# A change to a kernel

A Trainium2 kernel in Tile for eight cores. Each change is traced through the code before it is run; then its result is given, and at the end why.

## The inputs

From the reference program:

~~~python
kernel_name = 'mk_vit_tower_cls_d1_tok_img768_r4_731d1c'
~~~

The reference program's inputs, by name, type and shape, before any split over the cores:

~~~text
x: bfloat16 [32, 64, 64, 3]
cls_tok: bfloat16 [1, 1, 192]
L0_tok_W0: bfloat16 [192, 192]
L0_tok_b0: bfloat16 [192]
L0_tok_W1: bfloat16 [768, 192]
L0_tok_b1: bfloat16 [192]
L0_tok_W2: bfloat16 [3072, 192]
L0_tok_b2: bfloat16 [192]
L0_attn_Wq: bfloat16 [192, 512]
L0_attn_Wk: bfloat16 [192, 512]
L0_attn_Wv: bfloat16 [192, 768]
L0_attn_Wrk: bfloat16 [32, 512]
L0_attn_r_w_bias: bfloat16 [8, 64]
L0_attn_r_r_bias: bfloat16 [8, 64]
L0_attn_Wo: bfloat16 [768, 192]
L0_attn_bo: bfloat16 [192]
L0_ffn_in_weight: bfloat16 [768, 192]
L0_ffn_in_bias: bfloat16 [768]
L0_ffn_out_weight: bfloat16 [768, 192]
~~~

## The kernel

This version passes the check below.

~~~python
import numpy as np
import ml_dtypes
from concourse import mybir
AF = mybir.ActivationFunctionType
ALU = mybir.AluOpType
AX = mybir.AxisListType
BF = mybir.dt.bfloat16
F32 = mybir.dt.float32
T = 85
NTOK = 340
HT = 170
EPS = 1e-5
def input_shard_spec():
    return {"x": (("core_a", "core_b", "hbm"), None, None, None)}
def _positional(pos):
    nb = 16
    pow_rate = np.exp(np.log(T + 1) / nb).astype(np.float32)
    widths = pow_rate ** np.arange(1, nb + 1, dtype=np.float32) - np.float32(1.0)
    emb = (widths[None, :] > np.abs(pos)[:, None]).astype(np.float32)
    return np.concatenate([emb, np.sign(pos)[:, None] * emb], axis=-1)
NBIG = 176
C_ID, C_BIG, C_MASK = 0, 128, 128 + NBIG
NCONST = 128 + NBIG + 88
def _consts():
    c = np.zeros((128, NCONST), np.float32)
    c[:, C_ID:C_ID + 128] = np.eye(128)
    for j in range(4):
        u = np.arange(NBIG, dtype=np.float32) - 84 - j
        c[j * 32:(j + 1) * 32, C_BIG:C_BIG + NBIG] = _positional(u).T
        c[j * 32:(j + 1) * 32, C_MASK:C_MASK + 88] = (np.arange(88) % 4 == j)[None, :]
    ind = np.zeros((4, 4, T), np.float32)
    ind[0, :, 1:65] = 1
    ind[1, :, 65:81] = 1
    ind[2, :, 81:85] = 1
    ind[3, :, 0] = 1
    return c.astype(ml_dtypes.bfloat16), ind.reshape(4, NTOK).astype(ml_dtypes.bfloat16)
def kernel(tc, ins, outs):
    nc = tc.nc
    A = {k: v[:] for k, v in ins.items()}
    out = outs[0][:]
    cn, ind_np = _consts()
    cdram = nc.inline_tensor(cn, name="consts")
    idram = nc.inline_tensor(ind_np, name="indic")
    mm, tr = nc.tensor.matmul, nc.tensor.transpose
    act, dve, pool = nc.scalar, nc.vector, nc.gpsimd
    with tc.sbuf_pool(name="w", bufs=1) as wp, tc.psum_pool(name="ps", bufs=4) as pp:
        cur = [0]
        def ps(dt=F32):
            return pp.tile([128, 512 if dt == F32 else 1024], dt, name=f"ps{cur[0]}", tag=f"ps{cur[0]}")
        def sb(shape, name, dt=BF):
            return wp.tile(shape, dt, name=name)
        x_sb = sb([32, 1536], "x_sb")
        nc.sync.dma_start(out=x_sb[:], in_=A["x"].flatten().rearrange("(p f) -> p f", p=32))
        cst = sb([128, NCONST], "cst")
        nc.scalar.dma_start(out=cst[:], in_=cdram[:])
        w0 = sb([96, 2, 192], "w0")
        nc.sync.dma_start(out=w0[:], in_=A["L0_tok_W0"].rearrange("(p e) d -> p e d", e=2))
        w1 = sb([96, 2, 4, 192], "w1")
        nc.sync.dma_start(out=w1[:], in_=A["L0_tok_W1"].rearrange("(r p e) d -> p r e d", r=2, e=4))
        rows = sb([4, 192], "rows")
        for i, nm in enumerate(("L0_tok_b0", "L0_tok_b1", "L0_tok_b2")):
            nc.gpsimd.dma_start(out=rows[i:i + 1, :], in_=A[nm].unsqueeze(0))
        nc.gpsimd.dma_start(out=rows[3:4, :], in_=A["cls_tok"][0])
        indc = sb([4, NTOK], "indc")
        nc.scalar.dma_start(out=indc[:], in_=idram[:])
        wq_raw = sb([96, 2, 512], "wq_raw")
        nc.sync.dma_start(out=wq_raw[:], in_=A["L0_attn_Wq"].rearrange("(e p) d -> p e d", e=2))
        wrk = sb([32, 512], "wrk")
        nc.sync.dma_start(out=wrk[:], in_=A["L0_attn_Wrk"])
        w2 = []
        for q in range(4):
            t = sb([96, 8, 192], f"w2_{q}")
            nc.sync.dma_start(out=t[:], in_=A["L0_tok_W2"][q * 768:(q + 1) * 768, :].rearrange("(p e) d -> p e d", e=8))
            w2.append(t)
        wqs = sb([97, 2, 512], "wqs")
        nc.gpsimd.dma_start(out=wqs[96:97, 1, :], in_=A["L0_attn_r_w_bias"].flatten().unsqueeze(0))
        rrb = sb([4, 128], "rrb")
        nc.gpsimd.dma_start(out=rrb[:], in_=A["L0_attn_r_r_bias"].rearrange("(c h) k -> c (h k)", c=4))
        wk = sb([96, 2, 512], "wk")
        nc.sync.dma_start(out=wk[:], in_=A["L0_attn_Wk"].rearrange("(e p) d -> p e d", e=2))
        wv = sb([96, 2, 768], "wv")
        nc.sync.dma_start(out=wv[:], in_=A["L0_attn_Wv"].rearrange("(e p) d -> p e d", e=2))
        win = sb([128, 6, 192], "win")
        nc.sync.dma_start(out=win[:], in_=A["L0_ffn_in_weight"].rearrange("(p j) d -> p j d", j=6))
        wo = sb([128, 6, 192], "wo")
        nc.sync.dma_start(out=wo[:], in_=A["L0_attn_Wo"].rearrange("(p j) d -> p j d", j=6))
        wout = sb([128, 6, 192], "wout")
        nc.sync.dma_start(out=wout[:], in_=A["L0_ffn_out_weight"].rearrange("(p j) d -> p j d", j=6))
        bo = sb([1, 192], "bo")
        nc.gpsimd.dma_start(out=bo[:], in_=A["L0_attn_bo"].unsqueeze(0))
        inb = sb([97, 768], "inb")
        nc.gpsimd.dma_start(out=inb[96:97, :], in_=A["L0_ffn_in_bias"].unsqueeze(0))
        ident = cst[:, C_ID:C_ID + 128]
        mask = cst[:, C_MASK:C_MASK + T]
        ones = sb([128, HT], "ones")
        dve.memset(ones[:], 1.0)
        cm = sb([96, 2, 96], "cm")
        dve.memset(cm[:, 1, :], -1.0)
        dve.tensor_scalar(cm[:, 0, :], cst[0:96, 0:96], 192.0, -1.0, ALU.mult, ALU.add)
        epsb = sb([128, 2], "epsb", F32)
        dve.memset(epsb[:, 0:1], EPS)
        dve.memset(epsb[:, 1:2], -float(np.log(192.0)))
        act.preload_act_table_set("natural_log_exp_and_others")
        gblk, xn, xn2, v = [], [], [], []
        for h in range(2):
            g = sb([128, 22, 4, 16], f"gblk{h}")
            pool.memset(g[:, 21], 0.0)
            gblk.append(g)
            a = sb([97, 2, HT], f"xn{h}")
            pool.memset(a[96:97, 1, :], 1.0)
            xn.append(a)
            a = sb([97, 2, HT], f"xn2{h}")
            pool.memset(a[96:97, 1, :], 1.0)
            xn2.append(a)
            vv = []
            for b in range(2):
                a = sb([T, 8, 97], f"v{h}{b}")
                pool.memset(a[:, :, 96:97], 1.0)
                vv.append(a)
            v.append(vv)
        warm = sb([128, 512], "warm")
        dve.memset(warm[:], 0.0)
        wps = ps()
        for i in range(9):
            mm(wps[:], warm[:, 0:128], warm[:], start=True, stop=True)
        xts = []
        for (E, NW) in ((2, 8), (4, 4), (8, 2)):
            xs = sb([32, NW, 8, 192 // NW], f"xs{E}")
            dve.tensor_copy(xs[:], x_sb[:].rearrange("q (ph nw c) -> q nw ph c", ph=8, nw=NW))
            xv = xs[:].rearrange("q nw ph c -> q nw (ph c)").rearrange("q nw (i e) -> q nw i e", e=E)
            p = ps(BF)
            for e in range(E):
                for nw in range(NW):
                    o = (e * NW + nw) * 32
                    tr(p[0:96, o:o + 32], xv[:, nw, :, e], ident[0:32, 0:32])
            t = sb([96, E, NW, 4, 8], f"xt{E}")
            dve.tensor_copy(t[:].rearrange("p e w b n -> p (e w b n)"), p[0:96, 0:512])
            xts.append(t)
        x8t, x16t, x32t = xts
        h1 = sb([96, 2, NTOK], "h1")
        pe_ = []
        for e in range(2):
            p = ps()
            d = slice(e * 96, (e + 1) * 96)
            tk = p[0:96, 0:NTOK].rearrange("p (b t) -> p b t", b=4)
            mm(p[0:96, 0:NTOK], rows[:, d], indc[:], start=True, stop=False, skip_group_check=True)
            o8 = tk[:, :, 1:65].rearrange("p b (n w) -> p b n w", n=8)
            for k in range(2):
                mm(o8, w0[:, k, d], x8t[:, k].rearrange("p w b n -> p b n w"), start=False, stop=False, skip_group_check=True)
            pe_.append((p, tk, d))
        for e in range(2):
            p, tk, d = pe_[e]
            o16 = tk[:, :, 65:81].rearrange("p b (n w) -> p b n w", n=4)
            for r in range(2):
                for k in range(4):
                    rhs = x16t[:, k].rearrange("p w b (n r) -> p r b n w", r=2)[:, r]
                    mm(o16, w1[:, r, k, d], rhs, start=False, stop=False, skip_group_check=True)
        cur[0] = 1
        dve.tensor_scalar_mul(wqs[0:96], wq_raw[:], 0.125)
        wqt = sb([128, 4, 193], "wqt")
        wrkt = sb([128, 4, 32], "wrkt")
        p = ps(BF)
        for c in range(4):
            for e in range(2):
                tr(p[:, c * 192 + e * 96:c * 192 + (e + 1) * 96], wqs[0:96, e, c * 128:(c + 1) * 128], ident[0:96, 0:96])
        tr(p[:, 768:772], rrb[:], ident[0:4, 0:4])
        for c in range(4):
            tr(p[:, 800 + c * 32:832 + c * 32], wrk[:, c * 128:(c + 1) * 128], ident[0:32, 0:32])
        dve.tensor_copy(wqt[:, :, 0:192], p[:, 0:768].rearrange("p (c d) -> p c d", c=4))
        dve.tensor_copy(wqt[:, :, 192], p[:, 768:772])
        dve.tensor_copy(wrkt[:].rearrange("p c f -> p (c f)"), p[:, 800:928])
        cw = sb([97, 2, 2, 4, 128], "cw")
        for par in range(2):
            rs = slice(par * 64, par * 64 + 64)
            for e in range(2):
                p = ps()
                M = 96 + e
                for hh in range(4):
                    mm(p[0:M, hh * 128:(hh + 1) * 128], wqt[rs, hh, e * 96:e * 96 + M],
                       wrkt[rs, hh, :].unsqueeze(1).to_broadcast([64, 4, 32]),
                       start=(hh == 0), stop=(hh == 3), skip_group_check=True)
                act.activation(cw[0:M, e, par].rearrange("p h f -> p (h f)"), p[0:M, 0:512], AF.Copy)
        for q in range(4):
            for e in range(2):
                p, tk, d = pe_[e]
                o32 = tk[:, :, 81:85].rearrange("p b (n w) -> p b n w", n=2)
                for k in range(8):
                    rhs = x32t[:, k].rearrange("p w b (n q) -> p q b n w", q=4)[:, q]
                    mm(o32, w2[q][:, k, d], rhs, start=False, stop=(q == 3 and k == 7), skip_group_check=True)
        for e in range(2):
            dve.tensor_copy(h1[:, e, :], pe_[e][0][0:96, 0:NTOK])
        wint = sb([97, 2, 6, 128], "wint")
        pool.tensor_copy(wint[96:97, 1].rearrange("o j p -> o p j"), inb[96:97, :].rearrange("o (p j) -> o p j", j=6))
        for e in range(2):
            p = ps(BF)
            for j in range(6):
                tr(p[0:96, j * 128:(j + 1) * 128], win[:, j, e * 96:(e + 1) * 96], ident)
            dve.tensor_copy(wint[0:96, e].rearrange("p j q -> p (j q)"), p[0:96, 0:768])
        def layernorm(src, dst, h):
            p = ps()
            for eo in range(2):
                for ei in range(2):
                    mm(p[0:96, eo * HT:(eo + 1) * HT], cm[:, 0 if ei == eo else 1, :], src[ei],
                       start=(eo == 0 and ei == 0), stop=(ei == 1), skip_group_check=True)
            sq = sb([96, 2 * HT], f"sq{h}_{dst.name}")
            act.activation(sq[:], p[0:96, 0:2 * HT], AF.Square)
            vp = ps()
            for e in range(2):
                mm(vp[0:96, 0:HT], ones[0:96, 0:96], sq[:, e * HT:(e + 1) * HT], start=(e == 0), stop=(e == 1))
            lnv = sb([96, HT], f"ln{h}_{dst.name}", F32)
            act.activation(lnv[:], vp[0:96, 0:HT], AF.Ln, bias=epsb[0:96, 0:1], scale=1.0 / 192.0 ** 3)
            rstd = sb([96, HT], f"rs{h}_{dst.name}", F32)
            act.activation(rstd[:], lnv[:], AF.Exp, bias=epsb[0:96, 1:2], scale=-0.5)
            dve.tensor_tensor(dst[0:96], p[0:96, 0:2 * HT].rearrange("p (e t) -> p e t", e=2),
                              rstd[:].unsqueeze(1).to_broadcast([96, 2, HT]), op=ALU.mult)
        fin = [sb([T, 2, 192], f"fin{h}") for h in range(2)]
        every = [sb([T, 8, 384], f"every{h}") for h in range(2)]
        h2s, ots = [], []
        def attention(h):
            cur[0] = h
            ts = slice(h * HT, (h + 1) * HT)
            xh = xn[h]
            layernorm([h1[:, 0, ts], h1[:, 1, ts]], xh, h)
            K = (96, 97)
            gb = gblk[h]
            for hh in range(4):
                p = ps()
                for par in range(2):
                    for e in range(2):
                        mm(p[:, par * HT:(par + 1) * HT],
                           cw[0:K[e], e, par, hh, :],
                           xh[0:K[e], e, :], start=(par == 0 and e == 0), stop=(e == 1), skip_group_check=True)
                o = gb[:].rearrange("p a j (b r c) -> p (a j) b r c", b=2, r=2)[:, 0:T, :, :, hh].rearrange("p t b r -> p r b t")
                dve.tensor_tensor(o, p[:, 0:2 * HT].rearrange("p (r b t) -> p r b t", r=2, b=2),
                                  mask.unsqueeze(1).unsqueeze(1).to_broadcast([128, 2, 2, T]), op=ALU.mult)
            qt = sb([128, 4, HT], f"qt{h}")
            kt = sb([128, 4, HT], f"kt{h}")
            for (w, dst, isq) in ((wqs, qt, True), (wk, kt, False)):
                for cp in range(2):
                    p = ps()
                    for c2 in range(2):
                        c = cp * 2 + c2
                        for e in range(2):
                            kk = K[e] if isq else 96
                            mm(p[:, c2 * HT:(c2 + 1) * HT], w[0:kk, e, c * 128:(c + 1) * 128], xh[0:kk, e, :],
                               start=(c2 == 0 and e == 0), stop=(e == 1), skip_group_check=True)
                    act.activation(dst[:, cp * 2:cp * 2 + 2, :].rearrange("p c t -> p (c t)"), p[:, 0:2 * HT], AF.Copy)
            relt = sb([T, 16, T], f"relt{h}")
            for g0 in range(0, 22, 8):
                g1 = min(22, g0 + 8)
                p = ps()
                for a in range(g0, g1):
                    mm(p[0:T, (a - g0) * 64:(a - g0 + 1) * 64], cst[:, C_BIG + 84 - 4 * a:C_BIG + 84 - 4 * a + T],
                       gb[:, a].rearrange("p j n -> p (j n)"), start=(a == g0), stop=(a == g1 - 1), skip_group_check=True)
                t0, t1 = 4 * g0, min(T, 4 * g1)
                dve.tensor_copy(relt[:, :, t0:t1], p[0:T, 0:(t1 - t0) * 16].rearrange("s (t n) -> s n t", n=16))
            for b in range(2):
                for g in range(2):
                    p = ps()
                    for e in range(2):
                        mm(p[0:T, 0:384], xh[0:96, e, b * T:(b + 1) * T], wv[:, e, g * 384:(g + 1) * 384], start=(e == 0), stop=(e == 1))
                    act.activation(v[h][b][:, g * 4:(g + 1) * 4, 0:96], p[0:T, 0:384].rearrange("p (n v) -> p n v", n=4), AF.Copy)
            negm = sb([T, 16], f"negm{h}")
            pt = sb([T, 16, T], f"pt{h}")
            o_sb = sb([T, 2, 8, 96], f"o{h}")
            ot = sb([128, 6, HT], f"ot{h}")
            ots.append(ot)
            rec = sb([T, 16], f"rec{h}", F32)
            for b in range(2):
                bt = slice(b * T, (b + 1) * T)
                lp = [ps(), ps()]
                for par in range(2):
                    rs = slice(par * 64, par * 64 + 64)
                    for hh in range(4):
                        mm(lp[par][0:T, hh * T:(hh + 1) * T], qt[rs, hh, bt], kt[rs, hh, bt], start=(hh == 0), stop=False, skip_group_check=True)
                for par in range(2):
                    for hh in range(4):
                        i = b * 8 + par * 4 + hh
                        mm(lp[par][0:T, hh * T:(hh + 1) * T], relt[:, i, :], ident[0:T, 0:T], start=False, stop=(hh == 3), skip_group_check=True)
                    i = b * 8 + par * 4
                    dve.tensor_reduce(negm[:, i:i + 4], lp[par][0:T, 0:4 * T].rearrange("p (n s) -> p n s", n=4), axis=AX.X, op=ALU.max, negate=True)
                lt = [ps(), ps()]
                for par in range(2):
                    i = b * 8 + par * 4
                    mm(lt[par][0:T, 0:4 * T], ident[0:T, 0:T], relt[:, i:i + 4, :].rearrange("p n t -> p (n t)"), start=True, stop=False, skip_group_check=True)
                for par in range(2):
                    rs = slice(par * 64, par * 64 + 64)
                    for hh in range(4):
                        mm(lt[par][0:T, hh * T:(hh + 1) * T], kt[rs, hh, bt], qt[rs, hh, bt], start=False, stop=False, skip_group_check=True)
                for par in range(2):
                    for hh in range(4):
                        i = b * 8 + par * 4 + hh
                        mm(lt[par][0:T, hh * T:(hh + 1) * T], negm[:, i:i + 1].to_broadcast([T, T]), ident[0:T, 0:T], start=False, stop=(hh == 3), skip_group_check=True)
                    i = b * 8 + par * 4
                    act.activation(pt[:, i:i + 4, :].rearrange("p n t -> p (n t)"), lt[par][0:T, 0:4 * T], AF.Exp)
                for par in range(2):
                    p = ps()
                    for hh in range(4):
                        i = b * 8 + par * 4 + hh
                        mm(p[0:T, hh * 97:(hh + 1) * 97], pt[:, i, :], v[h][b][:, 2 * hh + par, :], start=(hh == 0), stop=(hh == 3), skip_group_check=True)
                    i = b * 8 + par * 4
                    pv = p[0:T, 0:388].rearrange("p (n v) -> p n v", n=4)
                    dve.reciprocal(rec[:, i:i + 4], pv[:, :, 96])
                    dve.tensor_tensor(o_sb[:, b].rearrange("p (n r) v -> p n r v", r=2)[:, :, par, :], pv[:, :, 0:96],
                                      rec[:, i:i + 4].unsqueeze(2).to_broadcast([T, 4, 96]), op=ALU.mult)
                p = ps(BF)
                ov = o_sb[:, b].rearrange("p n v -> p (n v)").rearrange("p (q c) -> p q c", c=6)
                for c in range(6):
                    tr(p[:, c * 86:c * 86 + T], ov[:, :, c], ident[0:T, 0:T])
                dve.tensor_copy(ot[:, :, bt], p[:, 0:516].rearrange("p (c t) -> p c t", c=6)[:, :, 0:T])
            p = ps()
            for e in range(2):
                d = slice(e * 96, (e + 1) * 96)
                po = p[0:96, e * HT:(e + 1) * HT]
                mm(po, bo[:, d], ones[0:1, 0:HT], start=(e == 0), stop=False, skip_group_check=True)
                for c in range(6):
                    mm(po, wo[:, c, d], ot[:, c, :], start=False, stop=(c == 5), skip_group_check=True)
            h2 = sb([96, 2, HT], f"h2{h}")
            dve.tensor_tensor(h2[:], p[0:96, 0:2 * HT].rearrange("p (e t) -> p e t", e=2), h1[:, :, ts], op=ALU.add)
            h2s.append(h2)
            layernorm([h2[:, 0, :], h2[:, 1, :]], xn2[h], h)
        def ffn(h):
            cur[0] = h
            K = (96, 97)
            gl = sb([128, 6, HT], f"gl{h}")
            for g in range(2):
                p = ps()
                for j3 in range(3):
                    j = g * 3 + j3
                    for e in range(2):
                        mm(p[:, j3 * HT:(j3 + 1) * HT], wint[0:K[e], e, j, :], xn2[h][0:K[e], e, :], start=(j3 == 0 and e == 0), stop=(e == 1), skip_group_check=True)
                act.activation(gl[:, g * 3:g * 3 + 3, :].rearrange("p j t -> p (j t)"), p[:, 0:3 * HT], AF.Gelu)
            p = ps()
            for r in range(2):
                for e in range(2):
                    mm(p[0:T, r * 192 + e * 96:r * 192 + (e + 1) * 96], h2s[h][:, e, :].rearrange("p (t r) -> p r t", r=2)[:, r, :], ident[0:96, 0:96],
                       start=(r == 0 and e == 0), stop=False, skip_group_check=True)
                for j in range(6):
                    mm(p[0:T, r * 192:(r + 1) * 192], gl[:, j, :].rearrange("p (t r) -> p r t", r=2)[:, r, :], wout[:, j, :],
                       start=False, stop=(j == 5), skip_group_check=True)
            dve.tensor_copy(fin[h][:].rearrange("p r d -> p (r d)"), p[0:T, 0:384])
        attention(0)
        attention(1)
        ffn(0)
        ffn(1)
        with tc.collective(replica_groups=[list(range(8))], shared_outs=[every[0][:], every[1][:]], sems=2) as cc:
            for h in range(2):
                inc = cc.remote_dma_broadcast_einops(every[h][:], fin[h][:].rearrange("p r d -> p (r d)"), remote_sem=cc.sems[h], repeat="R p f -> S p R f")
            for h in range(2):
                cc.wait_inc(cc.sems[h], inc, acquire=[every[h][:]])
        for h in range(2):
            dst = out.rearrange("b t d -> (b t) d").rearrange("(q h p r) d -> h p q (r d)", q=8, h=2, r=2)[h]
            nc.sync.dma_start(out=dst, in_=every[h][:])
~~~

## The check

Each version is built for the chip and then run in the instruction-level simulator with its race detector on. The run must end, and the outputs must be finite and agree with the reference within bounds. A version can fail by a data race, a semaphore race, a deadlock, NaN or inf, wrong values, a read of memory that it has not written, or a refusal by the build. The simulator fills memory that was never written with NaN and refuses most reads of bytes that still belong to an earlier tile. Tile gives a tile its slot at its first write; tiles of one tag take their slots in the order in which the code first writes them, while other ready work may be reordered; a deadlock over slots is found when the kernel is built.

## Change 1, to the kernel above

~~~diff
--- before.py
+++ after.py
@@ -49,33 +49,33 @@
             return pp.tile([128, 512 if dt == F32 else 1024], dt, name=f"ps{cur[0]}", tag=f"ps{cur[0]}")
         def sb(shape, name, dt=BF):
             return wp.tile(shape, dt, name=name)
-        x_sb = sb([32, 1536], "x_sb")
-        nc.sync.dma_start(out=x_sb[:], in_=A["x"].flatten().rearrange("(p f) -> p f", p=32))
+        x_sb = sb([64, 768], "x_sb")
+        nc.sync.dma_start(out=x_sb[:], in_=A["x"].flatten().rearrange("(p f) -> p f", p=64))
         cst = sb([128, NCONST], "cst")
         nc.scalar.dma_start(out=cst[:], in_=cdram[:])
         w0 = sb([96, 2, 192], "w0")
-        nc.sync.dma_start(out=w0[:], in_=A["L0_tok_W0"].rearrange("(p e) d -> p e d", e=2))
-        w1 = sb([96, 2, 4, 192], "w1")
-        nc.sync.dma_start(out=w1[:], in_=A["L0_tok_W1"].rearrange("(r p e) d -> p r e d", r=2, e=4))
+        nc.sync.dma_start(out=w0[:], in_=A["L0_tok_W0"].rearrange("(k p) d -> p k d", k=2))
+        w1 = sb([96, 8 * 192 + 32], "w1")
+        nc.scalar.dma_start(out=w1[:, 0:1536].rearrange("p (g f) -> p g f", g=4),
+                            in_=A["L0_tok_W1"].rearrange("(g p e) d -> p g (e d)", g=4, e=2))
+        wq = sb([97, 2, 512], "wq")
+        nc.sync.dma_start(out=wq[0:96], in_=A["L0_attn_Wq"].rearrange("(e p) d -> p e d", e=2))
         rows = sb([4, 192], "rows")
         for i, nm in enumerate(("L0_tok_b0", "L0_tok_b1", "L0_tok_b2")):
             nc.gpsimd.dma_start(out=rows[i:i + 1, :], in_=A[nm].unsqueeze(0))
         nc.gpsimd.dma_start(out=rows[3:4, :], in_=A["cls_tok"][0])
+        wrk = sb([32, 512], "wrk")
+        nc.scalar.dma_start(out=wrk[:], in_=A["L0_attn_Wrk"])
         indc = sb([4, NTOK], "indc")
         nc.scalar.dma_start(out=indc[:], in_=idram[:])
-        wq_raw = sb([96, 2, 512], "wq_raw")
-        nc.sync.dma_start(out=wq_raw[:], in_=A["L0_attn_Wq"].rearrange("(e p) d -> p e d", e=2))
-        wrk = sb([32, 512], "wrk")
-        nc.sync.dma_start(out=wrk[:], in_=A["L0_attn_Wrk"])
-        w2 = []
+        nc.gpsimd.dma_start(out=wq[96:97, 1, :], in_=A["L0_attn_r_w_bias"].flatten().unsqueeze(0))
+        rb = sb([8, 128], "rb")
+        nc.gpsimd.dma_start(out=rb[0:4], in_=A["L0_attn_r_r_bias"].rearrange("(c h) k -> c (h k)", c=4))
+        nc.gpsimd.dma_start(out=rb[4:8], in_=A["L0_attn_r_w_bias"].rearrange("(c h) k -> c (h k)", c=4))
+        w2 = sb([128, 24 * 192 + 32], "w2")
         for q in range(4):
-            t = sb([96, 8, 192], f"w2_{q}")
-            nc.sync.dma_start(out=t[:], in_=A["L0_tok_W2"][q * 768:(q + 1) * 768, :].rearrange("(p e) d -> p e d", e=8))
-            w2.append(t)
-        wqs = sb([97, 2, 512], "wqs")
-        nc.gpsimd.dma_start(out=wqs[96:97, 1, :], in_=A["L0_attn_r_w_bias"].flatten().unsqueeze(0))
-        rrb = sb([4, 128], "rrb")
-        nc.gpsimd.dma_start(out=rrb[:], in_=A["L0_attn_r_r_bias"].rearrange("(c h) k -> c (h k)", c=4))
+            nc.sync.dma_start(out=w2[:, q * 1152:(q + 1) * 1152].rearrange("p (g f) -> p g f", g=2),
+                              in_=A["L0_tok_W2"][q * 768:(q + 1) * 768, :].rearrange("(g p e) d -> p g (e d)", g=2, e=3))
         wk = sb([96, 2, 512], "wk")
         nc.sync.dma_start(out=wk[:], in_=A["L0_attn_Wk"].rearrange("(e p) d -> p e d", e=2))
         wv = sb([96, 2, 768], "wv")
@@ -92,16 +92,23 @@
         nc.gpsimd.dma_start(out=inb[96:97, :], in_=A["L0_ffn_in_bias"].unsqueeze(0))
         ident = cst[:, C_ID:C_ID + 128]
         mask = cst[:, C_MASK:C_MASK + T]
-        ones = sb([128, HT], "ones")
+        warm = sb([128, 512], "warm")
+        dve.memset(warm[:], 0.0)
+        ones = sb([128, 128], "ones")
         dve.memset(ones[:], 1.0)
-        cm = sb([96, 2, 96], "cm")
-        dve.memset(cm[:, 1, :], -1.0)
-        dve.tensor_scalar(cm[:, 0, :], cst[0:96, 0:96], 192.0, -1.0, ALU.mult, ALU.add)
-        epsb = sb([128, 2], "epsb", F32)
-        dve.memset(epsb[:, 0:1], EPS)
-        dve.memset(epsb[:, 1:2], -float(np.log(192.0)))
+        epsb = sb([128, 1], "epsb", F32)
+        dve.memset(epsb[:], EPS * 192.0 * 192.0)
         act.preload_act_table_set("natural_log_exp_and_others")
-        gblk, xn, xn2, v = [], [], [], []
+        xs8 = sb([64, 768 + 32], "xs8")
+        xs16 = sb([64, 768 + 64], "xs16")
+        xs32 = sb([64, 768], "xs32")
+        dve.memset(xs8[:, 768:], 0.0)
+        dve.memset(xs16[:, 768:], 0.0)
+        dve.memset(w1[:, 1536:], 0.0)
+        dve.memset(w2[:, 24 * 192:], 0.0)
+        wz = sb([128, 4, 2, 128], "wz")
+        pool.memset(wz[:], 0.0)
+        gblk, xn, xn2, v, kzs = [], [], [], [], []
         for h in range(2):
             g = sb([128, 22, 4, 16], f"gblk{h}")
             pool.memset(g[:, 21], 0.0)
@@ -112,90 +119,114 @@
             a = sb([97, 2, HT], f"xn2{h}")
             pool.memset(a[96:97, 1, :], 1.0)
             xn2.append(a)
+            kz = sb([128, 4, 2, HT], f"kz{h}")
+            pool.memset(kz[0:64, :, 1], 0.0)
+            pool.memset(kz[64:128, :, 0], 0.0)
+            kzs.append(kz)
             vv = []
             for b in range(2):
                 a = sb([T, 8, 97], f"v{h}{b}")
                 pool.memset(a[:, :, 96:97], 1.0)
                 vv.append(a)
             v.append(vv)
-        warm = sb([128, 512], "warm")
-        dve.memset(warm[:], 0.0)
+        cur[0] = 1
         wps = ps()
-        for i in range(9):
-            mm(wps[:], warm[:, 0:128], warm[:], start=True, stop=True)
-        xts = []
-        for (E, NW) in ((2, 8), (4, 4), (8, 2)):
-            xs = sb([32, NW, 8, 192 // NW], f"xs{E}")
-            dve.tensor_copy(xs[:], x_sb[:].rearrange("q (ph nw c) -> q nw ph c", ph=8, nw=NW))
-            xv = xs[:].rearrange("q nw ph c -> q nw (ph c)").rearrange("q nw (i e) -> q nw i e", e=E)
-            p = ps(BF)
-            for e in range(E):
-                for nw in range(NW):
-                    o = (e * NW + nw) * 32
-                    tr(p[0:96, o:o + 32], xv[:, nw, :, e], ident[0:32, 0:32])
-            t = sb([96, E, NW, 4, 8], f"xt{E}")
-            dve.tensor_copy(t[:].rearrange("p e w b n -> p (e w b n)"), p[0:96, 0:512])
-            xts.append(t)
-        x8t, x16t, x32t = xts
+        def warmup(n, N=512):
+            for _ in range(n):
+                mm(wps[:, 0:N], warm[:, 0:128], warm[:, 0:N], start=True, stop=True)
+        warmup(6)
+        xv = x_sb[:].rearrange("q (ph f) -> q ph f", ph=4)
+        dve.tensor_copy(xs8[:, 0:768].rearrange("q (w ph c) -> q w ph c", w=8, ph=4), xv.rearrange("q ph (w c) -> q w ph c", w=8))
+        dve.tensor_copy(xs16[:, 0:768].rearrange("q (w ph c) -> q w ph c", w=4, ph=4), xv.rearrange("q ph (w c) -> q w ph c", w=4))
+        dve.tensor_copy(xs32[:].rearrange("q (w ph c) -> q w ph c", w=2, ph=4), xv.rearrange("q ph (w c) -> q w ph c", w=2))
+        x8t = sb([96, 8, 64], "x8t")
+        x16t = sb([96, 2, 4, 4, 4, 2, 2], "x16t")
+        x32t = sb([128, 3, 2, 4, 2, 4, 2], "x32t")
+        i64 = ident[0:64, 0:64]
+        p = ps(BF)
+        for w in range(8):
+            tr(p[:, w * 64:(w + 1) * 64], xs8[:, w * 96:w * 96 + 128], i64)
+        dve.tensor_copy(x8t[:].rearrange("p w f -> p (w f)"), p[0:96, 0:512])
+        p = ps(BF)
+        for e in range(2):
+            for w in range(4):
+                o = (e * 4 + w) * 64
+                tr(p[:, o:o + 64], xs16[:, w * 192 + e:w * 192 + e + 255:2], i64)
+        dve.tensor_copy(x16t[:].rearrange("p e w b n r k -> p (e w b n r k)"), p[0:96, 0:512])
+        p = ps(BF)
+        for e in range(3):
+            for w in range(2):
+                o = (e * 2 + w) * 64
+                tr(p[:, o:o + 64], xs32[:, w * 384 + e:w * 384 + e + 382:3], i64)
+        act.activation(x32t[:].rearrange("p e w b n q k -> p (e w b n q k)"), p[:, 0:384], AF.Copy)
+        cur[0] = 0
         h1 = sb([96, 2, NTOK], "h1")
         pe_ = []
         for e in range(2):
             p = ps()
             d = slice(e * 96, (e + 1) * 96)
-            tk = p[0:96, 0:NTOK].rearrange("p (b t) -> p b t", b=4)
-            mm(p[0:96, 0:NTOK], rows[:, d], indc[:], start=True, stop=False, skip_group_check=True)
-            o8 = tk[:, :, 1:65].rearrange("p b (n w) -> p b n w", n=8)
-            for k in range(2):
-                mm(o8, w0[:, k, d], x8t[:, k].rearrange("p w b n -> p b n w"), start=False, stop=False, skip_group_check=True)
-            pe_.append((p, tk, d))
+            pe_.append((p, p[:, 0:NTOK].rearrange("p (b t) -> p b t", b=4), d))
         for e in range(2):
             p, tk, d = pe_[e]
-            o16 = tk[:, :, 65:81].rearrange("p b (n w) -> p b n w", n=4)
-            for r in range(2):
-                for k in range(4):
-                    rhs = x16t[:, k].rearrange("p w b (n r) -> p r b n w", r=2)[:, r]
-                    mm(o16, w1[:, r, k, d], rhs, start=False, stop=False, skip_group_check=True)
+            mm(p[0:96, 0:NTOK], rows[:, d], indc[:], start=True, stop=False, skip_group_check=True)
+        for e in range(2):
+            p, tk, d = pe_[e]
+            o8 = tk[0:96, :, 1:65].rearrange("p b (n w) -> p b n w", n=8)
+            for k in range(2):
+                mm(o8, w0[:, k, d], x8t[:].rearrange("p w (b n k) -> p k b n w", b=4, k=2)[:, k], start=False, stop=False, skip_group_check=True)
+        for r in range(2):
+            for k in range(2):
+                for c in range(2):
+                    for e in range(2):
+                        p, tk, d = pe_[e]
+                        o16 = tk[0:96, :, 65:81].rearrange("p b (n w) -> p b n w", n=4)
+                        wi = ((r * 2 + k) * 2 + c) * 192 + e * 96
+                        mm(o16, w1[:, wi:wi + 96], x16t[:, c, :, :, :, r, k].rearrange("p w b n -> p b n w"),
+                           start=False, stop=False, skip_group_check=True)
         cur[0] = 1
-        dve.tensor_scalar_mul(wqs[0:96], wq_raw[:], 0.125)
-        wqt = sb([128, 4, 193], "wqt")
-        wrkt = sb([128, 4, 32], "wrkt")
+        cm = sb([96, 2, 96], "cm")
+        dve.memset(cm[:, 1, :], -1.0)
+        dve.tensor_scalar(cm[:, 0, :], cst[0:96, 0:96], 192.0, -1.0, ALU.mult, ALU.add)
+        dve.tensor_scalar_mul(wq[96:97, 1, :], wq[96:97, 1, :], 8.0)
         p = ps(BF)
         for c in range(4):
-            for e in range(2):
-                tr(p[:, c * 192 + e * 96:c * 192 + (e + 1) * 96], wqs[0:96, e, c * 128:(c + 1) * 128], ident[0:96, 0:96])
-        tr(p[:, 768:772], rrb[:], ident[0:4, 0:4])
-        for c in range(4):
-            tr(p[:, 800 + c * 32:832 + c * 32], wrk[:, c * 128:(c + 1) * 128], ident[0:32, 0:32])
-        dve.tensor_copy(wqt[:, :, 0:192], p[:, 0:768].rearrange("p (c d) -> p c d", c=4))
-        dve.tensor_copy(wqt[:, :, 192], p[:, 768:772])
-        dve.tensor_copy(wrkt[:].rearrange("p c f -> p (c f)"), p[:, 800:928])
-        cw = sb([97, 2, 2, 4, 128], "cw")
+            tr(p[:, c * 32:c * 32 + 32], wrk[:, c * 128:(c + 1) * 128], ident[0:32, 0:32])
+        tr(p[:, 128:136], rb[:], ident[0:8, 0:8])
         for par in range(2):
             rs = slice(par * 64, par * 64 + 64)
-            for e in range(2):
-                p = ps()
-                M = 96 + e
-                for hh in range(4):
-                    mm(p[0:M, hh * 128:(hh + 1) * 128], wqt[rs, hh, e * 96:e * 96 + M],
-                       wrkt[rs, hh, :].unsqueeze(1).to_broadcast([64, 4, 32]),
-                       start=(hh == 0), stop=(hh == 3), skip_group_check=True)
-                act.activation(cw[0:M, e, par].rearrange("p h f -> p (h f)"), p[0:M, 0:512], AF.Copy)
+            dve.tensor_copy(wz[rs, :, par, :].rearrange("p h (j f) -> p h j f", j=4),
+                            p[rs, 0:128].rearrange("p (h f) -> p h f", h=4).unsqueeze(2).to_broadcast([64, 4, 4, 32]))
+        rbt = sb([128, 8], "rbt", F32)
+        dve.tensor_copy(rbt[:], p[:, 128:136])
+        dif = sb([128, 4], "dif", F32)
+        dve.tensor_tensor(dif[:], rbt[:, 0:4], rbt[:, 4:8], op=ALU.subtract)
+        cur[0] = 0
         for q in range(4):
-            for e in range(2):
-                p, tk, d = pe_[e]
-                o32 = tk[:, :, 81:85].rearrange("p b (n w) -> p b n w", n=2)
-                for k in range(8):
-                    rhs = x32t[:, k].rearrange("p w b (n q) -> p q b n w", q=4)[:, q]
-                    mm(o32, w2[q][:, k, d], rhs, start=False, stop=(q == 3 and k == 7), skip_group_check=True)
-        for e in range(2):
-            dve.tensor_copy(h1[:, e, :], pe_[e][0][0:96, 0:NTOK])
+            for k in range(2):
+                for c in range(3):
+                    for e in range(2):
+                        p, tk, d = pe_[e]
+                        o32 = tk[0:96, :, 81:85].rearrange("p b (n w) -> p b n w", n=2)
+                        wi = ((q * 2 + k) * 3 + c) * 192 + e * 96
+                        mm(o32, w2[:, wi:wi + 96], x32t[:, c, :, :, :, q, k].rearrange("p w b n -> p b n w"),
+                           start=False, stop=(q == 3 and k == 1 and c == 2), skip_group_check=True)
+        for h in range(2):
+            for e in range(2):
+                dve.tensor_copy(h1[:, e, h * HT:(h + 1) * HT], pe_[e][0][0:96, h * HT:(h + 1) * HT])
+        cur[0] = 1
         wint = sb([97, 2, 6, 128], "wint")
-        pool.tensor_copy(wint[96:97, 1].rearrange("o j p -> o p j"), inb[96:97, :].rearrange("o (p j) -> o p j", j=6))
-        for e in range(2):
-            p = ps(BF)
-            for j in range(6):
-                tr(p[0:96, j * 128:(j + 1) * 128], win[:, j, e * 96:(e + 1) * 96], ident)
-            dve.tensor_copy(wint[0:96, e].rearrange("p j q -> p (j q)"), p[0:96, 0:768])
+        boc = sb([96, 2], "boc", F32)
+        def late_prep():
+            pool.tensor_copy(wint[96:97, 1].rearrange("o j p -> o p j"), inb[96:97, :].rearrange("o (p j) -> o p j", j=6))
+            for e in range(2):
+                p = ps(BF)
+                for j in range(6):
+                    tr(p[0:96, j * 128:(j + 1) * 128], win[:, j, e * 96:(e + 1) * 96], ident)
+                if e == 1:
+                    for f in range(2):
+                        tr(p[0:96, 768 + 2 * f:769 + 2 * f], bo[:, f * 96:(f + 1) * 96], ident[0:1, 0:1])
+                    dve.tensor_copy(boc[:], p[0:96, 768:772:2])
+                act.activation(wint[0:96, e].rearrange("p j q -> p (j q)"), p[0:96, 0:768], AF.Copy)
         def layernorm(src, dst, h):
             p = ps()
             for eo in range(2):
@@ -203,14 +234,14 @@
                     mm(p[0:96, eo * HT:(eo + 1) * HT], cm[:, 0 if ei == eo else 1, :], src[ei],
                        start=(eo == 0 and ei == 0), stop=(ei == 1), skip_group_check=True)
             sq = sb([96, 2 * HT], f"sq{h}_{dst.name}")
-            act.activation(sq[:], p[0:96, 0:2 * HT], AF.Square)
+            act.activation(sq[:], p[0:96, 0:2 * HT], AF.Square, scale=float(192.0 ** -0.5))
             vp = ps()
             for e in range(2):
                 mm(vp[0:96, 0:HT], ones[0:96, 0:96], sq[:, e * HT:(e + 1) * HT], start=(e == 0), stop=(e == 1))
+            rstd = sb([96, HT], f"rs{h}_{dst.name}", F32)
             lnv = sb([96, HT], f"ln{h}_{dst.name}", F32)
-            act.activation(lnv[:], vp[0:96, 0:HT], AF.Ln, bias=epsb[0:96, 0:1], scale=1.0 / 192.0 ** 3)
-            rstd = sb([96, HT], f"rs{h}_{dst.name}", F32)
-            act.activation(rstd[:], lnv[:], AF.Exp, bias=epsb[0:96, 1:2], scale=-0.5)
+            act.activation(lnv[:], vp[0:96, 0:HT], AF.Ln, bias=epsb[0:96, 0:1])
+            act.activation(rstd[:], lnv[:], AF.Exp, scale=-0.5)
             dve.tensor_tensor(dst[0:96], p[0:96, 0:2 * HT].rearrange("p (e t) -> p e t", e=2),
                               rstd[:].unsqueeze(1).to_broadcast([96, 2, HT]), op=ALU.mult)
         fin = [sb([T, 2, 192], f"fin{h}") for h in range(2)]
@@ -223,28 +254,37 @@
             layernorm([h1[:, 0, ts], h1[:, 1, ts]], xh, h)
             K = (96, 97)
             gb = gblk[h]
+            kz = kzs[h]
+            qt = sb([128, 4, HT], f"qt{h}")
+            qr = sb([128, 4, HT], f"qr{h}")
+            for cp in range(2):
+                p = ps()
+                for c2 in range(2):
+                    c = cp * 2 + c2
+                    for e in range(2):
+                        mm(p[:, c2 * HT:(c2 + 1) * HT], wq[0:K[e], e, c * 128:(c + 1) * 128], xh[0:K[e], e, :],
+                           start=(c2 == 0 and e == 0), stop=(e == 1), skip_group_check=True)
+                for c2 in range(2):
+                    c = cp * 2 + c2
+                    act.activation(qr[:, c, :], p[:, c2 * HT:(c2 + 1) * HT], AF.Identity, bias=dif[:, c:c + 1], scale=0.125)
+                act.activation(qt[:, cp * 2:cp * 2 + 2, :].rearrange("p c t -> p (c t)"), p[:, 0:2 * HT], AF.Copy, scale=0.125)
+            for cp in range(2):
+                p = ps()
+                for c2 in range(2):
+                    c = cp * 2 + c2
+                    for e in range(2):
+                        mm(p[:, c2 * HT:(c2 + 1) * HT], wk[:, e, c * 128:(c + 1) * 128], xh[0:96, e, :],
+                           start=(c2 == 0 and e == 0), stop=(e == 1), skip_group_check=True)
+                for par in range(2):
+                    rs = slice(par * 64, par * 64 + 64)
+                    act.activation(kz[rs, cp * 2:cp * 2 + 2, par, :], p[rs, 0:2 * HT].rearrange("p (c t) -> p c t", c=2), AF.Copy)
             for hh in range(4):
                 p = ps()
                 for par in range(2):
-                    for e in range(2):
-                        mm(p[:, par * HT:(par + 1) * HT],
-                           cw[0:K[e], e, par, hh, :],
-                           xh[0:K[e], e, :], start=(par == 0 and e == 0), stop=(e == 1), skip_group_check=True)
-                o = gb[:].rearrange("p a j (b r c) -> p (a j) b r c", b=2, r=2)[:, 0:T, :, :, hh].rearrange("p t b r -> p r b t")
+                    mm(p[:, par * HT:(par + 1) * HT], wz[:, hh, par, :], qr[:, hh, :], start=(par == 0), stop=True, skip_group_check=True)
+                o = gb[:].rearrange("p a j (b c r) -> p (a j) b c r", b=2, r=2)[:, 0:T, :, hh, :].rearrange("p t b r -> p r b t")
                 dve.tensor_tensor(o, p[:, 0:2 * HT].rearrange("p (r b t) -> p r b t", r=2, b=2),
                                   mask.unsqueeze(1).unsqueeze(1).to_broadcast([128, 2, 2, T]), op=ALU.mult)
-            qt = sb([128, 4, HT], f"qt{h}")
-            kt = sb([128, 4, HT], f"kt{h}")
-            for (w, dst, isq) in ((wqs, qt, True), (wk, kt, False)):
-                for cp in range(2):
-                    p = ps()
-                    for c2 in range(2):
-                        c = cp * 2 + c2
-                        for e in range(2):
-                            kk = K[e] if isq else 96
-                            mm(p[:, c2 * HT:(c2 + 1) * HT], w[0:kk, e, c * 128:(c + 1) * 128], xh[0:kk, e, :],
-                               start=(c2 == 0 and e == 0), stop=(e == 1), skip_group_check=True)
-                    act.activation(dst[:, cp * 2:cp * 2 + 2, :].rearrange("p c t -> p (c t)"), p[:, 0:2 * HT], AF.Copy)
             relt = sb([T, 16, T], f"relt{h}")
             for g0 in range(0, 22, 8):
                 g1 = min(22, g0 + 8)
@@ -269,54 +309,49 @@
             for b in range(2):
                 bt = slice(b * T, (b + 1) * T)
                 lp = [ps(), ps()]
-                for par in range(2):
-                    rs = slice(par * 64, par * 64 + 64)
-                    for hh in range(4):
-                        mm(lp[par][0:T, hh * T:(hh + 1) * T], qt[rs, hh, bt], kt[rs, hh, bt], start=(hh == 0), stop=False, skip_group_check=True)
-                for par in range(2):
-                    for hh in range(4):
-                        i = b * 8 + par * 4 + hh
-                        mm(lp[par][0:T, hh * T:(hh + 1) * T], relt[:, i, :], ident[0:T, 0:T], start=False, stop=(hh == 3), skip_group_check=True)
-                    i = b * 8 + par * 4
-                    dve.tensor_reduce(negm[:, i:i + 4], lp[par][0:T, 0:4 * T].rearrange("p (n s) -> p n s", n=4), axis=AX.X, op=ALU.max, negate=True)
+                for g in range(2):
+                    for c in range(2):
+                        mm(lp[g][0:T, c * HT:(c + 1) * HT].rearrange("p (r s) -> p r s", r=2), qt[:, 2 * g + c, bt], kz[:, 2 * g + c, :, bt],
+                           start=(c == 0), stop=False, skip_group_check=True)
+                    i = b * 8 + g * 4
+                    for n in range(4):
+                        mm(lp[g][0:T, n * T:(n + 1) * T], relt[:, i + n, :], ident[0:T, 0:T], start=False, stop=(n == 3), skip_group_check=True)
+                    dve.tensor_reduce(negm[:, i:i + 4], lp[g][0:T, 0:4 * T].rearrange("p (n s) -> p n s", n=4), axis=AX.X, op=ALU.max, negate=True)
                 lt = [ps(), ps()]
-                for par in range(2):
-                    i = b * 8 + par * 4
-                    mm(lt[par][0:T, 0:4 * T], ident[0:T, 0:T], relt[:, i:i + 4, :].rearrange("p n t -> p (n t)"), start=True, stop=False, skip_group_check=True)
-                for par in range(2):
-                    rs = slice(par * 64, par * 64 + 64)
-                    for hh in range(4):
-                        mm(lt[par][0:T, hh * T:(hh + 1) * T], kt[rs, hh, bt], qt[rs, hh, bt], start=False, stop=False, skip_group_check=True)
-                for par in range(2):
-                    for hh in range(4):
-                        i = b * 8 + par * 4 + hh
-                        mm(lt[par][0:T, hh * T:(hh + 1) * T], negm[:, i:i + 1].to_broadcast([T, T]), ident[0:T, 0:T], start=False, stop=(hh == 3), skip_group_check=True)
-                    i = b * 8 + par * 4
-                    act.activation(pt[:, i:i + 4, :].rearrange("p n t -> p (n t)"), lt[par][0:T, 0:4 * T], AF.Exp)
-                for par in range(2):
+                for g in range(2):
+                    i = b * 8 + g * 4
+                    mm(lt[g][0:T, 0:4 * T], ident[0:T, 0:T], relt[:, i:i + 4, :].rearrange("p n t -> p (n t)"), start=True, stop=False, skip_group_check=True)
+                    for n in range(4):
+                        mm(lt[g][0:T, n * T:(n + 1) * T], kz[:, 2 * g + n // 2, n % 2, bt], qt[:, 2 * g + n // 2, bt], start=False, stop=False, skip_group_check=True)
+                for g in range(2):
+                    i = b * 8 + g * 4
+                    for n in range(4):
+                        mm(lt[g][0:T, n * T:(n + 1) * T], negm[:, i + n:i + n + 1].to_broadcast([T, T]), ident[0:T, 0:T], start=False, stop=(n == 3), skip_group_check=True)
+                    act.activation(pt[:, i:i + 4, :].rearrange("p n t -> p (n t)"), lt[g][0:T, 0:4 * T], AF.Exp)
+                for g in range(2):
                     p = ps()
-                    for hh in range(4):
-                        i = b * 8 + par * 4 + hh
-                        mm(p[0:T, hh * 97:(hh + 1) * 97], pt[:, i, :], v[h][b][:, 2 * hh + par, :], start=(hh == 0), stop=(hh == 3), skip_group_check=True)
-                    i = b * 8 + par * 4
+                    i = b * 8 + g * 4
+                    for n in range(4):
+                        mm(p[0:T, n * 97:(n + 1) * 97], pt[:, i + n, :], v[h][b][:, g * 4 + n, :], start=(n == 0), stop=(n == 3), skip_group_check=True)
                     pv = p[0:T, 0:388].rearrange("p (n v) -> p n v", n=4)
                     dve.reciprocal(rec[:, i:i + 4], pv[:, :, 96])
-                    dve.tensor_tensor(o_sb[:, b].rearrange("p (n r) v -> p n r v", r=2)[:, :, par, :], pv[:, :, 0:96],
+                    dve.tensor_tensor(o_sb[:, b, g * 4:g * 4 + 4, :], pv[:, :, 0:96],
                                       rec[:, i:i + 4].unsqueeze(2).to_broadcast([T, 4, 96]), op=ALU.mult)
                 p = ps(BF)
                 ov = o_sb[:, b].rearrange("p n v -> p (n v)").rearrange("p (q c) -> p q c", c=6)
                 for c in range(6):
                     tr(p[:, c * 86:c * 86 + T], ov[:, :, c], ident[0:T, 0:T])
                 dve.tensor_copy(ot[:, :, bt], p[:, 0:516].rearrange("p (c t) -> p c t", c=6)[:, :, 0:T])
+            if h == 0:
+                late_prep()
             p = ps()
             for e in range(2):
                 d = slice(e * 96, (e + 1) * 96)
-                po = p[0:96, e * HT:(e + 1) * HT]
-                mm(po, bo[:, d], ones[0:1, 0:HT], start=(e == 0), stop=False, skip_group_check=True)
                 for c in range(6):
-                    mm(po, wo[:, c, d], ot[:, c, :], start=False, stop=(c == 5), skip_group_check=True)
+                    mm(p[0:96, e * HT:(e + 1) * HT], wo[:, c, d], ot[:, c, :], start=(e == 0 and c == 0), stop=(c == 5), skip_group_check=True)
             h2 = sb([96, 2, HT], f"h2{h}")
-            dve.tensor_tensor(h2[:], p[0:96, 0:2 * HT].rearrange("p (e t) -> p e t", e=2), h1[:, :, ts], op=ALU.add)
+            for e in range(2):
+                dve.scalar_tensor_tensor(h2[:, e, :], p[0:96, e * HT:(e + 1) * HT], boc[:, e:e + 1], h1[:, e, ts], op0=ALU.add, op1=ALU.add)
             h2s.append(h2)
             layernorm([h2[:, 0, :], h2[:, 1, :]], xn2[h], h)
         def ffn(h):
~~~

### Trace

1. Inventory of the diff, in its order.
 - Loads: `x_sb` becomes [64, 768]; `w0`, `w1`, `w2` get new row splits, `w1` and `w2` with 32 pad columns; `wq` [97,2,512] replaces `wq_raw`/`wqs`; `rb` [8,128] replaces `rrb`.
 - Constants: `ones` shrinks to [128,128], `epsb` to [128,1]; pad memsets, `wz` and `kz{h}` memsets are added; `cm` moves later.
 - Patch embedding: `xs8/xs16/xs32`, transposes in tag `ps1`, `x8t/x16t/x32t`, new matmul indices. `pe_` stays in tag `ps0`.
 - `cw`, `wqt`, `wrkt` go; `wz`, `rbt`, `dif` come; `late_prep` holds `wint` and `boc`.
 - Layernorm scaling changes. Attention uses `qr`, `kz` and head order `g*4+n`. The output bias moves to `scalar_tensor_tensor`.

2. Does the new x layout match the weights at patch 8? Each partition holds 4 image rows, so q = b*16 + n*2 + k. Feature index is ph*24 + c, and half k covers 96k to 96k+95. `rearrange("(k p) d -> p k d", k=2)` gives exactly row k*96+p. `xs8[:, w*96:w*96+128]` at w=7 ends at column 800, the tile width; columns 768 to 799 are set by `dve.memset(xs8[:, 768:], 0.0)`. `x8t` is rows 0:96, and its rhs `p k b n w` is [96,4,8,8], the shape of `o8`. The placement holds.

3. Patch 16: q = b*16 + n*4 + r*2 + k, feature = (r*2+k)*192 + ph*48 + c. The weight row is g*192 + p*2 + e, stored at g*384 + e*192, and `wi = ((r * 2 + k) * 2 + c) * 192 + e * 96` gives the same column; last trip 7*192+96 = 1440, ending at 1536. The transpose slice `w*192+e : w*192+e+255 : 2` has 128 elements; for w=3, e=1 the last index is 831, inside 832, and columns 768:832 are zeroed. Columns past the 96th are another window's data, in rows 96:128 of PSUM, which the copy of `p[0:96, 0:512]` skips.

4. Patch 32: q = b*16 + n*8 + q*2 + k, feature = q*768 + k*384 + ph*96 + c = q*768 + k*384 + p*3 + e, p < 128. The slice of 382 step 3 has 128 elements, last index 384+2+381 = 767. The weight DMA puts (q,k,e) at q*1152 + k*576 + e*192, equal to `wi`; last 23*192+96+96 = 4608. The pad memset starts at 4608, disjoint. The transposes fill 6*64 = 384 columns, and the ACT copy reads 384.

5. PSUM accumulation of the embedding. Each `e` has its own bank. The `rows` matmul with `start=True` covers all 340 columns before any `start=False`. The Trainium skill's PSUM page says a matmul without `first_mm` adds where the bit is set, and matmuls complete in program order; interleaving e0 and e1 touches different banks. `stop` falls on q=3, k=1, c=2. Good.

6. Could the tags deadlock? `ps1` receives `wps`, three transpose tiles, then the `wrk` tile, which waits for `wps`; `warmup(6)` is its only use, so it frees. `ps0` receives `pe_` twice and then attention(0), whose first tile can take a third slot and needs `h1`, read from `pe_`. Later `lp` and `lt` hold four slots together; the next tile waits for `lp[0]`, freed by its `tensor_reduce`. `late_prep` takes two `ps0` tiles, each drained by copies. No cycle.

7. Query scaling. Row 96 of `wq` is multiplied by 8, then `scale=0.125` gives 0.125q + r_w_bias in `qt`. `qr` adds `dif` = r_r_bias − r_w_bias, giving 0.125q + r_r_bias, which the old `wqt` column 192 supplied. `rb` rows 0:4 are r_r, 4:8 are r_w; the transpose gives [128,8] with column c for chunk c, as `dif[:, c:c+1]` expects. `wq[96, 0]` is never written; `K = (96, 97)` keeps e=0 at 96 rows.

8. `wz`: the Pool memset writes it all, then DVE writes half `rs` for each `par`, with wrk repeated four times along j. The contraction over 128 rows of `qr[:, hh, :]` therefore selects one head. The par=1 matmul has `start=False`; par=0's start cleared the bank's bits, so its fresh columns 170:340 are overwritten, not summed with stale data.

9. Head order. `gb` is now "(b c r)", index b*8 + 2*hh + par. `relt` keeps that order, and the readers use `i = b*8+g*4+n`. For g=1, c=1, r=1: chunk 3, upper half, head 7; column c*170 + r*85 = 255 = 3*T, n=3, i+n = b*8+7. `kz` zero halves: `kz[0:64, :, 1]` and `kz[64:128, :, 0]`; ACT writes the complements, so every byte read is written. `lt` uses chunk 2g+n//2 and parity n%2, the same heads. `v[..., g*4+n]` and `o_sb[:, b, g*4:g*4+4]` are in natural order, as `2*hh+par` was.

10. Layernorm. p = 192(x−m); squaring with scale 192^-0.5 and summing gives 192²·var. The bias is EPS·192², so Exp(−0.5 Ln) is 1/(192·sqrt(var+eps)), and the product with p is right. The missing Exp bias is consistent, since log 192 is now inside. `ones[0:96, 0:96]` still fits; the only reader of `ones` to HT columns was removed.

11. `boc`: is a one-element transpose safe? The skill's PSUM page warns that an odd count zeroes the half-word after the last element. Outputs sit at bf16 columns 768 and 770, bytes 1536 and 1540, separate aligned words; columns 769 and 771 are not read, as `p[0:96, 768:772:2]` takes 768 and 770. `wint` reads 0:768. Column f is bias f*96.., matching `boc[:, e:e+1]`.
 `scalar_tensor_tensor` has one PSUM tensor input, an fp32 scalar and an SBUF tensor, all from partition 0: legal for VectorE. `late_prep` is traced before that read, in attention(0).

12. Output projection: e=0, c=0 starts the bank; e=1, c=0 finds clear bits in columns 170:340 and overwrites. `h1` is written in halves h*170, and both are complete before use.

13. Removed names: `wqs`, `wqt`, `cw`, `kt`, `rrb` and `epsb[:, 1:2]` have no reader left. SBUF growth is a few KiB and the tiles stay far below the limit. `AF.Copy` with an immediate scale and `AF.Identity` with a [128,1] bias fit the ACTIVATE form func(scale·in+bias).

14. Weighing: no fault followed from any place. The riskiest new accesses are the padded strided transposes, closed by `dve.memset(xs16[:, 768:], 0.0)` with last index 831, and the one-column `boc` transposes, closed by their spacing of two. The remaining doubt is an unseen builder rule on those operands. The forecast is a pass.

Verdict before the run: it passes the check (chance of passing: 86 in 100).

### Result

The version passed the check.

## Why change 1 passed

A near version read memory that it had not written, or went out of bounds:

~~~text
concourse.bass_interp.WorkerFailure: Worker process crashed during simulation: 1 (exit code 1), 2 (exit code 1), 3 (exit code 1), 4 (exit code 1), 5 (exit code 1), 6 (exit code 1), 7 (exit code 1), 8 (exit code 1)
Worker 1 raised RuntimeError: Attempt to read data for sbuf tensor boc_319 (id: 50) accessed memory that's uninitialized
(The other workers' errors are in this exception's `raised`, and on stderr.)
~~~

From that version to this one:

~~~diff
--- before.py
+++ after.py
@@ -343,4 +343,6 @@
                     tr(p[:, c * 86:c * 86 + T], ov[:, :, c], ident[0:T, 0:T])
                 dve.tensor_copy(ot[:, :, bt], p[:, 0:516].rearrange("p (c t) -> p c t", c=6)[:, :, 0:T])
+            if h == 0:
+                late_prep()
             p = ps()
             for e in range(2):
@@ -374,5 +376,4 @@
             dve.tensor_copy(fin[h][:].rearrange("p r d -> p (r d)"), p[0:T, 0:384])
         attention(0)
-        late_prep()
         attention(1)
         ffn(0)
~~~

The change could most easily have broken at the new tile `boc`. Its only writer is `dve.tensor_copy(boc[:], p[0:96, 768:772:2])` inside `late_prep`. Its readers are the two `dve.scalar_tensor_tensor(... boc[:, e:e+1] ...)` trips in `attention(h)`, first for h=0. Tile orders a read after the writes that the code has already traced, so a write traced later cannot supply it.

The lines `if h == 0:` and `late_prep()` stand before the output projection of `attention(0)`, so `boc` is written ahead of the first read; h=1 reuses it.

The near version differs only in the place of that call: it put `late_prep()` after `attention(0)`. There the first `scalar_tensor_tensor` came before any write of `boc`, and all eight workers crashed; the error printed, worker 1's, names the uninitialized `boc_319`. `wint`, also filled by `late_prep`, is read only in `ffn`, after both calls, so it survives either placement.

The rule comes from the code order and the message. The values hold too: the two bias transposes land at columns 768 and 770, in separate 4-byte words, and only those columns are read into `boc`.

The trace in hindsight. The forecast was right. Step 11 decided it: it names the `boc` write and notes that "`late_prep` is traced before that read".

Step 14 ranks the strided transposes and the spacing of the `boc` transposes as riskiest; the near run puts the risk in the order of the call, which step 11 had already closed.

Step 6 stands when recounted: `wps` and three transpose tiles fill the four slots of `ps1`, so the fifth, the `wrk` tile, waits for `wps`, which frees after the `warmup(6)` matmuls. Step 13 is false in "SBUF growth is a few KiB": counted per partition, the tiles removed or made smaller (`cw`, `wqt`, `wq_raw`, `kt`, the old `xs` and `w2` tiles among them) outweigh `wz`, `kz` and `qr`, and the total falls by about 9 KiB. Its conclusion that the tiles fit is unaffected.

The pass settles step 14's builder doubt, since the version was built; it was run in the simulator and not on a chip.

To carry over. When a change moves the preparation of a tile into a helper called later, compare the place of the call in traced order with the first reader of every tile that the helper writes.
